# A change to a kernel

A Trainium2 kernel in raw Bass. Each change is traced through the code before it is run; then its result is given, and at the end why.

## The inputs

From the reference program:

~~~python
kernel_name = 'mk_macaron_d1_jaxref_r8_ff24c4'
~~~

The reference program's inputs, by name, type and shape:

~~~text
L0_attn_hidden_states: float32 [1, 2048, 256]
L0_attn_in_proj_w: float32 [256, 1344]
L0_attn_conv_w: float32 [768, 4]
L0_attn_conv_b: float32 [768]
L0_attn_A_log: float32 [64]
L0_attn_D: float32 [64]
L0_attn_dt_bias: float32 [64]
L0_attn_norm_w: float32 [512]
L0_attn_out_proj_w: float32 [512, 256]
L0_ffn_lut: float32 [16]
L0_ffn_gate_idx: int32 [688, 256]
L0_ffn_up_idx: int32 [688, 256]
L0_ffn_down_idx: int32 [256, 688]
~~~

## The kernel

This version passes the check below. Parts that the changes do not touch are left out, as marked.

~~~python
from contextlib import ExitStack
import concourse.bass as bass
from concourse import mybir
F32 = mybir.dt.float32
F32R = mybir.dt.float32r
I32 = mybir.dt.int32
ALU = mybir.AluOpType
ACT = mybir.ActivationFunctionType
P = 128
L = 2048
HID = 256
KC = HID // P
TILES = L // P
GT = 4
GROUPS = TILES // GT
GN = GT * P
FF = 688
FCH = 6
FLAST = FF - 5 * P
LUT = 16
INTER = 512
HEADS = 64
PD = INTER // HEADS
NS = 128
KCONV = 4
CONV = INTER + 2 * NS
PROJ = 2 * INTER + 2 * NS + HEADS
PCH = 11
# ... lines 29 to 31 left out
BLOCKS = L // Q
HG = 16
EPS = 1e-5
MUP_Z, MUP_X = 0.25, 0.5
GUC = 11
def split_mm(pe, out, w_hi, w_lo, x_hi, x_lo, start, stop):
# ... lines 38 to 44 stand in the diff
        gu_idx = sb("gu_idx", [P, GUC, HID], I32)
        dn_idx = sb("dn_idx", [P, 2, FF], I32)
        mask = [sb(f"mask{b}", [P, LUT, HID], F32R) for b in range(2)]
        lut = sb("lut_bc", [P, LUT])
        lut_h, lut_l = sb("lut_h", [P, LUT], F32R), sb("lut_l", [P, LUT], F32R)
        diag = sb("diag", [P, LUT, 2, P], F32R)
        win_raw = sb("win_raw", [P, KC, PROJ])
        wout_raw = sb("wout_raw", [P, 4, HID])
        bank = [ctx.enter_context(nc.psum_tensor(f"look{b}", [P, 2, 2, P], F32)) for b in range(2)]
        idx_pad, gate_in, up_in, mix_in, down_in, lut_in, x_in, small_in, win_in, wout_in = map(sem, (
            "idx_pad", "gate_in", "up_in", "mix_in", "down_in", "lut_in", "x_in", "small_in", "win_in", "wout_in"))
        lut_ok, diag_ok, mask_ok, prod_ok, evac_ok, zeroed, split_hi, wout_s, split_lo, ident_ok = map(sem, (
            "lut_ok", "diag_ok", "mask_ok", "prod_ok", "evac_ok", "zeroed", "split_hi", "wout_s", "split_lo",
            "ident_ok"))
# ... lines 59 to 76 stand in the diff
                sp.dma_start(T["conv_b"][:, :], A["conv_b"].rearrange("(k p) -> p k", p=P)).then_inc(small_in, 16)
                sp.dma_start(T["conv_w"][:, :, :], A["conv_w"].rearrange("(k p) j -> p k j", p=P)
                             ).then_inc(small_in, 16)
                for half in range(2):
                    r = slice(HEADS * half, HEADS * half + HEADS)
                    sp.dma_start(T["a_log"][r, :], A["A_log"].unsqueeze(1)).then_inc(small_in, 16)
                    sp.dma_start(T["dt_b"][r, :], A["dt_bias"].unsqueeze(1)).then_inc(small_in, 16)
                for hh in range(HG):
                    sp.dma_start(T["d_ch"][PD * hh:PD * hh + PD, :],
                                 A["D"].rearrange("(g h) -> h g", h=HG)[hh:hh + 1, :].broadcast_to([PD, 4])
                                 ).then_inc(small_in, 16)
            sp.wait_ge(x_in, 16)
            sp.wait_ge(small_in, 16 * (7 + HG))
        @block.gpsimd
        def _(pool):
            pool.memset(T["ident"][:, :], 0.0).then_inc(ident_ok, 1)
            pool.wait_ge(ident_ok, 1)
            pool.affine_select(out=T["ident"][:, :], in_=T["ident"][:, :], compare_op=ALU.not_equal, fill=1.0,
                               base=0, pattern=[[-1, P]], channel_multiplier=1).then_inc(ident_ok, 1)
            pool.memset(gu_idx[:, GUC - 1, :], LUT).then_inc(idx_pad, 1)
            pool.memset(T["ones"][:, :], 1.0)
# ... lines 98 to 103 stand in the diff
                               ALU.subtract)
            pool.tensor_tensor(win[:, 1, :, PCH - 1, HEADS:P], win_raw[:, :, PROJ - HEADS:PROJ],
                               win[:, 0, :, PCH - 1, HEADS:P].bitcast(F32), ALU.subtract)
            pool.wait_ge(split_hi, 3)
            pool.tensor_tensor(wout[:, 1, :, :], wout_raw[:, :, :], wout[:, 0, :, :].bitcast(F32), ALU.subtract)
        @block.vector
        def _(dve):
# ... lines 111 to 116 left out
            for k in range(LUT):
                for hl, part in enumerate((lut_h, lut_l)):
                    dve.tensor_scalar(diag[:, k, hl, :], T["ident"][:, :], part[:, k:k + 1].bitcast(F32), None,
                                      ALU.mult).then_inc(diag_ok, 1)
            def masks(b, src, n, unit):
                dve.wait_ge(prod_ok, unit + 1)
                for k in range(LUT):
# ... lines 124 to 132 stand in the diff
            masks(0, gu_idx[:, GUC - 1, :], HID, GUC - 1)
# ... lines 134 to 148 stand in the diff
                for n, (dst, rows) in enumerate(squares):
# ... lines 150 to 156 stand in the diff
            evac(0, GUC - 1, [(wgu[:, :, kc, GUC - 1, :], P) for kc in range(KC)])
            act.wait_ge(zeroed, 2)
            for n, (m, _, _, fs) in enumerate(DOWN):
                evac((GUC + n) % 2, GUC + n, [(wd[0:rows, :, f, P * m:P * m + P], rows) for f, rows in fs])
            act.wait_ge(wout_in, 16)
            act.wait_ge(small_in, 16 * (7 + HG))
            for k in range(4):
                act.activation(wout_raw[:, k, :], wout_raw[:, k, :], ACT.Copy,
                               scale=T["norm_w"][:, k:k + 1]).then_inc(wout_s, 1)
            act.wait_ge(wout_s, 4)
            act.activation(wout[:, 0, :, :], wout_raw[:, :, :], ACT.Copy).then_inc(split_hi, 1)
        @block.tensor
        def _(pe):
            pe.wait_ge(diag_ok, 2 * LUT)
            def lookup(b, unit):
                pe.wait_ge(evac_ok, unit + 1)
                for n in range(2):
                    for k in range(LUT):
                        if n == 0 and k % 4 == 0:
                            pe.wait_ge(mask_ok, unit * LUT + k + 4)
# ... lines 177 to 190 stand in the diff
        self.mv = sb("mv", [P, GT, 2])
# ... lines 192 to 255 stand in the diff
        gate = [ps(f"gate{b}", [P, GN]) for b in range(2)]
        up = [ps(f"up{b}", [P, GN]) for b in range(2)]
        down = [ps(f"down{b}", [P, 2, HID]) for b in range(2)]
        gate_ok, up_ok, silu_ok, h_ok, h_hi, h_lo = map(sem, ("gate_ok", "up_ok", "silu_ok", "h_ok", "h_hi", "h_lo"))
        down_ok, res_ok, hz, stored = map(sem, ("down_ok", "res_ok", "hz", "stored"))
        wgu, wd, x_res = T["wgu"], T["wd"], T["x_res"]
        xflat = x_res[:, :, :].rearrange("p t c -> p (t c)")
        PAIRS = GT // 2
        block = ctx.enter_context(nc.Block())
        def rows(c):
# ... lines 266 to 276 stand in the diff
                    dve.wait_ge(silu_ok, g * FCH + c + 1)
                    if c < FCH - 1:
                        dve.wait_ge(up_ok, g * (FCH - 1) + c + 1)
                        other = up[c % 2][:, :]
                    else:
                        other = gate[c % 2][64:64 + r, :]
                    dve.tensor_tensor(h[0:r, :], sg[c % 2][0:r, :], other, ALU.mult).then_inc(h_ok, 1)
                    dve.wait_ge(h_hi, g * FCH + c + 1)
                    dve.tensor_tensor(hT[0:r, 1, c, :], h[0:r, :], hT[0:r, 0, c, :].bitcast(F32),
                                      ALU.subtract).then_inc(h_lo, 1)
                    if ahead and c == 0:
                        norm.dve_stats(dve, g + 1)
                    if ahead and c == 2:
                        norm.dve_xn(dve, g + 1)
                    dve.wait_ge(h_lo, g * FCH + c + 1)
                if ahead:
                    norm.dve_lo(dve, g + 1)
                for j in range(PAIRS):
                    dve.wait_ge(down_ok, g * PAIRS + j + 1)
# ... lines 296 to 312 stand in the diff
                    act.wait_ge(gate_ok, g * FCH + c + 1)
                    act.activation(sg[c % 2][0:r, :], gate[c % 2][0:r, :], ACT.Silu).then_inc(silu_ok, 1)
                    act.wait_ge(h_ok, g * FCH + c + 3)
# ... lines 316 to 327 stand in the diff
                    pe.wait_ge(h_ok, g * FCH + c + 1)
                    parts = [(gate[c % 2], c, gate_ok), (up[c % 2], 5 + c, up_ok)] if c < FCH - 1 \
                        else [(gate[c % 2], GUC - 1, gate_ok)]
                    for bank, wc, done in parts:
                        for kc in range(KC):
# ... lines 333 to 354 stand in the diff
                for name in ("wgu", "wd"):
                    chip = T[name][tuple([slice(None)] * len(T[name].shape))].bitcast(F32)
                    sp.dma_start(T[name + "_dram"], chip).then_inc(stored, 16)
                sp.wait_ge(stored, 32)
            else:
                dst = out[0].rearrange("(t p) c -> p t c", p=P)
                for g in range(GROUPS):
# ... lines 362 to 372 stand in the diff
        bank = [ctx.enter_context(nc.psum_tensor(f"pj{b}", [P, GN], F32)) for b in range(4)]
        mm_ok, ev_ok, carry_v, carry_p, tap_v, tap_p = map(sem, ("mm_ok", "ev_ok", "carry_v", "carry_p", "tap_v", "tap_p"))
        w_ok, prod_ok, seen = map(sem, ("w_ok", "prod_ok", "seen"))
        win, cv, zs = T["win"], T["cv"], T["zs"]
        cw, cb = T["conv_w"], T["conv_b"]
        ORDER = (10, 8, 9, 4, 5, 6, 7, 0, 1, 2, 3)
        V_CH, P_CH = (0, 1, 2, 3), (4, 5)
        EV_FREE = 3
        block = ctx.enter_context(nc.Block())
        def evacuated(g, place):
            return g * PCH + (place + 1 + EV_FREE)
        @block.vector
# ... lines 385 to 398 stand in the diff
                    dst = cv[:, c, bass.ds(g * GN, GN)]
                    for k in range(HALO):
                        if k:
                            dve.wait_ge(tap_v, g * (HALO * len(V_CH)) + n)
                        dve.scalar_tensor_tensor(dst, pre[:, c, k:k + GN], cw[:, c, k:k + 1], dst,
                                                 ALU.mult, ALU.add).then_inc(tap_v, 1)
# ... lines 405 to 412 stand in the diff
        @block.gpsimd
# ... lines 414 to 424 stand in the diff
                    after(ev_ok, evacuated(g, ORDER.index(4 + c)))
                    for k in range(HALO):
                        if n or j:
                            after(tap_p, g * (HALO * len(P_CH)) + n)
                        pool.tensor_scalar(prod[:, :], pre[:, c, k:k + GN], cw[:, c, k:k + 1], None,
                                           ALU.mult).then_inc(prod_ok, 1)
                        n += 1
                        after(prod_ok, g * (HALO * len(P_CH)) + n)
# ... lines 433 to 446 stand in the diff
                    src = bank[place % 4][:, :]
                    if c < 4:
                        act.activation(zs[:, c, bass.ds(g * GN, GN)], src, ACT.Silu, scale=MUP_Z).then_inc(ev_ok, 1)
                    elif c < 4 + XCH:
                        x = c - 4
                        if x in V_CH:
                            act.wait_ge(carry_v, g * len(V_CH) + V_CH.index(x) + 1)
                        else:
                            act.wait_ge(carry_p, g * len(P_CH) + P_CH.index(x) + 1)
                        act.activation(pre[:, x, HALO:HALO + GN], src, ACT.Copy)
                        act.activation(cv[:, x, bass.ds(g * GN, GN)], src, ACT.Identity, scale=cw[:, x, HALO:HALO + 1],
                                       bias=cb[:, x:x + 1]).then_inc(ev_ok, 1)
# ... lines 459 to 470 stand in the diff
                    last_user = place - 4 if place >= 4 else PCH - 4 + (place + 1) % 4 - PCH
                    pe.wait_ge(ev_ok, g * PCH + max(last_user + 1 + EV_FREE, 1))
                    for kc in range(KC):
# ... lines 474 to 480 stand in the diff
            over_groups(pe, body)
def build_decay(nc, T):
    with ExitStack() as ctx:
        sb = lambda n, s, d=F32: ctx.enter_context(nc.sbuf_tensor(n, s, d))
        sem = lambda n: ctx.enter_context(nc.semaphore(n))
        H = L // 2
# ... lines 487 to 489 left out
        A = sb("A_neg", [P, 1])
# ... lines 491 to 493 left out
        pt_dt = ctx.enter_context(nc.psum_tensor("pt_dt", [P, HT, 2, HEADS], F32))
        pt_cp = ctx.enter_context(nc.psum_tensor("pt_cp", [P, HT, 2, HEADS], F32))
        pt_d = ctx.enter_context(nc.psum_tensor("pt_d", [HB, P], F32))
        abs_ok, exp_ok, ln_ok, eA_ok, a_ok, u_ok, nd_ok, s_ok, dt_ok, A_ok = map(sem, (
            "abs_ok", "exp_ok", "ln_ok", "eA_ok", "a_ok", "u_ok", "nd_ok", "s_ok", "dt_ok", "A_ok"))
        a0_ok, az_ok, cp_ok, dend_ok, dendT_ok, zero_ok, dma_ok = map(sem, (
            "a0_ok", "az_ok", "cp_ok", "dend_ok", "dendT_ok", "zero_ok", "dma_ok"))
        tr_d, tr_dt, tr_cp = map(sem, ("tr_d", "tr_dt", "tr_cp"))
        halves = [(k, slice(HEADS * k, HEADS * k + HEADS)) for k in range(2)]
        raw = T["dt_raw"]
        block = ctx.enter_context(nc.Block())
        def store_a(eng, k, r):
            eng.wait_ge(az_ok, 1)
            eng.dma_start(T["a_dram"].rearrange("b h i -> h b i")[:, HB * k:HB * k + HB, :],
                          a[r, :].rearrange("h (b i) -> h b i", i=Q)).then_inc(dma_ok, 16)
        @block.vector
        def _(dve):
# ... lines 511 to 515 left out
            dve.tensor_scalar(A[:, :], eA[:, :], -1.0, None, ALU.mult).then_inc(A_ok, 1)
# ... lines 517 to 541 left out
        def _(act):
# ... lines 543 to 551 left out
            act.activation(a[:, :], dt[:, :], ACT.Exp, scale=A[:, 0:1]).then_inc(a_ok, 1)
            store_a(act, *halves[1])
            act.wait_ge(tr_dt, 1)
            act.activation(T["dt_tok"][:, :, :].rearrange("p (k t) h -> p k t h", k=2),
                           pt_dt[:, :, :, :].rearrange("p t k h -> p k t h"), ACT.Copy)
            act.wait_ge(tr_cp, 1)
            for b in range(NB // 2, NB):
                for q in range(4):
                    act.activation(
                        T["cp_g"][Q * q:Q * q + Q, :, b, :].rearrange("p (k t) h -> p k t h", k=2),
                        pt_cp[Q * b:Q * b + Q, :, :, HG * q:HG * q + HG].rearrange("p t k h -> p k t h"), ACT.Copy)
# ... lines 563 to 566 left out
        def _(pe):
            pe.wait_ge(dt_ok, 2)
            for t in range(HT):
                last = pe.transpose(pt_dt[:, t, :, :].rearrange("p k h -> p (k h)"), dt[:, P * t:P * t + P],
                                    T["ident"][:, :])
            last.then_inc(tr_dt, 1)
            pe.wait_ge(cp_ok, 1)
            for t in range(HT):
                last = pe.transpose(pt_cp[:, t, :, :].rearrange("p k h -> p (k h)"), cp[:, P * t:P * t + P],
                                    T["ident"][:, :])
            last.then_inc(tr_cp, 1)
# ... lines 578 to 580 left out
        def _(sp):
            store_a(sp, *halves[0])
            sp.wait_ge(dendT_ok, 1)
            sp.dma_start(T["dend_dram"].rearrange("(k b) h -> b k h", k=2),
                         dendT[:, :].rearrange("b (k h) -> b k h", k=2)).then_inc(dma_ok, 16)
            sp.wait_ge(dma_ok, 48)
def build_scan(nc, T):
    with ExitStack() as ctx:
        sb = lambda n, s, d=F32: ctx.enter_context(nc.sbuf_tensor(n, s, d))
        ps = lambda n, s: ctx.enter_context(nc.psum_tensor(n, s, F32))
        sem = lambda n: ctx.enter_context(nc.semaphore(n))
        HI = HEADS * Q
        d0 = [sb(f"d0_{b}", [P, HI]) for b in range(2)]
        dend = [sb(f"dend_{b}", [P, NB, HEADS]) for b in range(2)]
        eye_q = sb("eye_q", [P, HG * Q])
        lmat = sb("lmat", [P, HEADS, Q])
        mmat = sb("mmat", [P, HEADS, Q])
        xbd = sb("xbd", [P, HEADS, NB, PD])
        xT = [sb(f"xs_{b}", [P, 4, P]) for b in range(4)]
# ... lines 600 to 612 left out
        ytr, outp = ps("ytr", [P, NB, P]), ps("outp", [P, HID])
        names = ("scan_ok", "smul_ok", "xs_ok", "bc_ok", "tr_ok", "gs_ok", "bm_ok", "xdt_ok", "xbd_ok", "xr_ok",
                 "m_ok", "new_ok", "add_ok", "yint_ok", "intra_ok", "yi_ok", "y_ok", "ytr_ok", "yf_ok", "sq_ok",
                 "u_ok", "uhi_ok", "ulo_ok", "red_ok", "ss_ok", "ve_ok", "rs_ok", "out_ok", "res_ok", "set_ok",
                 "eye_ok")
        s = {n: sem("c_" + n) for n in names}
        d0_in = [sem(f"d0_in{b}") for b in range(2)]
        dend_in = [sem(f"dend_in{b}") for b in range(2)]
        loaded = sem("ffn_loaded")
        FREE = dict(scan_ok=2, smul_ok=8, m_ok=2, yint_ok=2, new_ok=4, intra_ok=1, xdt_ok=1, bm_ok=4, gs_ok=1,
                    add_ok=2, y_ok=1, yf_ok=16, res_ok=1, xbd_ok=4, ytr_ok=1, sq_ok=1, uhi_ok=1, ss_ok=1,
                    out_ok=1, u_ok=1, ulo_ok=1, red_ok=1, ve_ok=2)
        PER = dict(smul_ok=4, new_ok=4, bm_ok=4, add_ok=4, xbd_ok=4, yf_ok=4)
        cv, zs, x_res, wout = T["cv"], T["zs"], T["x_res"], T["wout"]
# ... lines 627 to 630 left out
        def count(name, tile, after=0, part=0):
            i, c = tile
            per = PER.get(name, 1)
            base = FREE.get(name, 0) + (part if part else per)
            return times((i, c + after), per) + base
        def wait(eng, name, tile, after=0, part=0):
            value = count(name, tile, after, part)
            if tile[0] is not None or value > 0:
                eng.wait_ge(s[name], value)
# ... lines 640 to 651 left out
        def _(sp):
            with sp.Fori(0, TILES // 4) as i:
                for c in range(4):
                    tile = (i, c)
                    wait(sp, "scan_ok", tile, -2)
                    for b in range(NB):
                        src = T["a_dram"].rearrange("b h i -> b (h i)")[bass.ds(i * 16 + c * 4 + b, 1), :]
                        sp.dma_start(d0[c % 2][Q * b:Q * b + Q, :], src.broadcast_to([Q, HI])).then_inc(d0_in[c % 2], 16)
                    wait(sp, "smul_ok", tile, -2)
                    src = T["dend_dram"].rearrange("(t b) h -> t (b h)", b=NB)[bass.ds(i * 4 + c, 1), :]
                    sp.dma_start(dend[c % 2][:, :, :].rearrange("p b h -> p (b h)"),
                                 src.broadcast_to([P, NB * HEADS])).then_inc(dend_in[c % 2], 16)
            wait(sp, "xs_ok", (None, TILES - 1))
            wait(sp, "bc_ok", (None, TILES - 1))
            for name in ("wgu", "wd"):
                chip = T[name][tuple([slice(None)] * len(T[name].shape))].bitcast(F32)
                sp.dma_start(chip, T[name + "_dram"]).then_inc(loaded, 16)
            sp.wait_ge(loaded, 32)
        @block.scalar
        def _(act):
# ... lines 672 to 677 left out
            def silus(n):
                tok = bass.ds(times(n, P), P)
                wait(act, "yf_ok", n, -4)
                act.activation(xT[n[1] % 4][:, :, :], cv[:, 0:4, tok], ACT.Silu).then_inc(s["xs_ok"], 1)
                wait(act, "yint_ok", n, -4)
                act.activation(bc[n[1] % 4][:, :, :], cv[:, 4:6, tok], ACT.Silu).then_inc(s["bc_ok"], 1)
            def step(c, i, do_a, do_b, do_c):
                a, z = (i, c), (i, c - 2)
                if do_a:
                    wait(act, "tr_ok", a)
                    wait(act, "m_ok", a, -2)
                    act.activation(gs[c % 2][:, :], BG[:, NS:NS + Q], ACT.Copy).then_inc(s["gs_ok"], 1)
                    wait(act, "new_ok", a, -2)
                    for b in range(NB):
                        r = slice(Q * b, Q * b + Q)
                        act.activation(bm[c % 2][r, b, :], BG[r, 0:NS], ACT.Copy).then_inc(s["bm_ok"], 1)
# ... lines 694 to 713 left out
        def _(dve):
# ... lines 715 to 730 left out
            def step(c, i, do_a, do_b, do_c):
                a, b_, z = (i, c), (i, c - 1), (i, c - 2)
                if do_a:
# ... lines 734 to 737 left out
                    dve.tensor_tensor(xdt[:, :].rearrange("p (h d) -> p h d", d=PD),
                                      X[:, :].rearrange("p (h d) -> p h d", d=PD),
                                      dt.unsqueeze(2).broadcast_to([P, HEADS, PD]), ALU.mult).then_inc(s["xdt_ok"], 1)
                if do_c:
# ... lines 742 to 752 left out
                    dve.tensor_tensor(u[:, :].rearrange("p (g t) -> p g t", g=4),
                                      yf[:, :].rearrange("p (g t) -> p g t", g=4),
                                      zs[:, :, bass.ds(times(z, P), P)], ALU.mult).then_inc(s["u_ok"], 1)
# ... lines 756 to 775 left out
                if do_c:
                    wait(dve, "ss_ok", z)
                    dve.tensor_scalar(ve[:, :], BG[:, NS + Q:NS + Q + 1], 1.0 / INTER, EPS, ALU.mult, ALU.add
                                      ).then_inc(s["ve_ok"], 1)
# ... lines 780 to 783 left out
                if do_a:
# ... lines 785 to 787 left out
                    dve.tensor_tensor(xr[:, :].rearrange("p (h d) -> p h d", d=PD),
                                      xdt[:, :].rearrange("p (h d) -> p h d", d=PD),
                                      lmat[:, :, Q - 1:Q].broadcast_to([P, HEADS, PD]), ALU.mult
                                      ).then_inc(s["xr_ok"], 1)
                if do_b:
                    wait(dve, "yint_ok", b_)
                    wait(dve, "ytr_ok", b_, -1)
                    cp = T["cp_g"][:, :, :, :].rearrange("p t b h -> p (t b h)")[:, bass.ds(times(b_, HEADS), HEADS)]
                    dve.tensor_tensor(y[:, :].rearrange("p (h d) -> p h d", d=PD),
                                      yint[:, :, :].rearrange("p b (h d) -> p (b h) d", d=PD),
                                      cp.unsqueeze(2).broadcast_to([P, HEADS, PD]), ALU.mult).then_inc(s["yi_ok"], 1)
# ... lines 799 to 802 left out
                if do_c:
                    wait(dve, "out_ok", z)
                    wait(dve, "rs_ok", z)
                    xt = x_res[:, :, :].rearrange("p t c -> p (t c)")[:, bass.ds(times(z, HID), HID)]
                    dve.scalar_tensor_tensor(xt, outp[:, :], rstd[:, 0:1], xt, ALU.mult, ALU.add
                                             ).then_inc(s["res_ok"], 1)
            pipeline(dve, step)
        @block.gpsimd
        def _(pool):
# ... lines 812 to 818 left out
            for b in range(NB):
                part = eye_q[Q * b:Q * b + Q, :].rearrange("p (h i) -> p h i", i=Q)
                ins = pool.affine_select(out=part, in_=part, compare_op=ALU.not_equal, fill=1.0, base=0,
                                         pattern=[[0, HG], [-1, Q]], channel_multiplier=1)
            ins.then_inc(s["eye_ok"], 1)
            def step(c, i, do_a, do_b, do_c):
                a, b_, z = (i, c), (i, c - 1), (i, c - 2)
                if do_b:
                    pool.wait_ge(dend_in[(c - 1) % 2], half(b_) * 16)
                    for b in range(NB):
                        wait(pool, "add_ok", b_, 0, b) if b else wait(pool, "add_ok", b_, -1)
                        src = s0[(c - 1) % 2][:, :] if b == 0 else s123[:, b - 1, :]
                        pool.tensor_tensor(tmp[:, :].rearrange("p (h d) -> p h d", d=PD),
                                           src.rearrange("p (h d) -> p h d", d=PD),
                                           dend[(c - 1) % 2][:, b, :].unsqueeze(2).broadcast_to([P, HEADS, PD]),
                                           ALU.mult).then_inc(s["smul_ok"], 1)
                if do_c:
                    wait(pool, "ve_ok", z)
                    wait(pool, "res_ok", z, -1)
                    pool.tensor_tensor(rstd[:, :], ve[:, :], T["m_half"][:, 0:1], ALU.pow).then_inc(s["rs_ok"], 1)
                if do_a:
# ... lines 840 to 842 left out
                    pool.tensor_tensor(mmat[:, :, :], lmat[:, :, :],
                                       gs[c % 2][:, :].unsqueeze(1).broadcast_to([P, HEADS, Q]), ALU.mult
# ... lines 845 to 847 left out
        def _(pe):
# ... lines 849 to 861 left out
            def step(c, i, do_a, do_b, do_c):
                a, b_, z = (i, c), (i, c - 1), (i, c - 2)
                if do_a:
                    wait(pe, "xs_ok", a)
                    wait(pe, "xdt_ok", a, -1)
                    for g in range(4):
                        pe.transpose(X[:, P * g:P * g + P], xT[c % 4][:, g, :], T["ident"][:, :])
# ... lines 869 to 871 left out
                    wait(pe, "ve_ok", a, -3)
                    pe.transpose(BG[:, 0:NS], bc[c % 4][:, 0, :], T["ident"][:, :])
                    for b in range(NB):
                        r = slice(Q * b, Q * b + Q)
# ... lines 876 to 910 left out
                if do_c:
                    wait(pe, "ulo_ok", z)
                    wait(pe, "res_ok", z, -1)
                    for k in range(4):
                        ins = split_mm(pe, outp[:, :], uh[:, 0, k, :], uh[:, 1, k, :], wout[:, 0, k, :],
# ... lines 916 to 918 left out
def build(nc, A, out):
    T = {}
    for name, shape, dt in (("a_dram", (BLOCKS, HEADS, Q), F32), ("dend_dram", (BLOCKS, HEADS), F32),
                            ("wgu_dram", (P, 2, KC, GUC, P), F32), ("wd_dram", (P, 2, FCH, HID), F32)):
        T[name] = nc.dram_tensor(name, shape, dt, kind="Internal").ap()
    with ExitStack() as base:
        def put(stack, *tensors, side="left"):
            for name, shape, *dt in tensors:
                T[name] = stack.enter_context(nc.sbuf_tensor(f"{name}_{len(T)}", shape, (dt or [F32])[0], side=side))
        put(base, ("x_res", [P, TILES, HID]), ("wout", [P, 2, 4, HID], F32R), ("ident", [P, P]), ("ones", [P, 1]),
            ("m_half", [P, GT]), ("norm_w", [P, 4]), ("conv_b", [P, XCH]), ("conv_w", [P, XCH, KCONV]),
# ... lines 930 to 954 stand in the diff
            down="L0_ffn_down_idx")
def kernel(**inputs):
    import numpy as _np
    import concourse.bacc as _bacc
    from concourse.bass_utils import run_bass_kernel_spmd as _run
    nc = _bacc.Bacc("TRN2", target_bir_lowering=False, num_devices=1)
    arrays, args = {}, {}
    for short, name in _INS.items():
        a = _np.ascontiguousarray(inputs[name])
        arrays[f"in_{short}"] = a
        args[short] = nc.dram_tensor(f"in_{short}", a.shape, mybir.dt.from_np(a.dtype), kind="ExternalInput").ap()
    out = nc.dram_tensor("out_0", (1, L, HID), F32, kind="ExternalOutput").ap()
    build(nc, args, out)
    return _run(nc, [arrays], core_ids=[0]).results[0]["out_0"]
~~~

## The check

Each version is built for the chip and then run in the instruction-level simulator with its race detector on. The run must end, and the outputs must be finite and agree with the reference within bounds. A version can fail by a data race, a semaphore race, a deadlock, NaN or inf, wrong values, a read of memory that it has not written, or a refusal by the build. The simulator fills memory that was never written with NaN and refuses most reads of bytes that still belong to an earlier tile.

## Change 1, to the kernel above

~~~diff
--- before.py
+++ after.py
@@ -38,7 +38,7 @@
     pe.matmul(out, w_hi, x_hi, start=start, stop=False)
     pe.matmul(out, w_hi, x_lo, start=False, stop=False)
     return pe.matmul(out, w_lo, x_hi, start=False, stop=stop)
-def build_weights(nc, T, A):
+def build_weights(nc, T, A, norm):
     with ExitStack() as ctx:
         sb = lambda n, s, d=F32: ctx.enter_context(nc.sbuf_tensor(n, s, d))
         sem = lambda n: ctx.enter_context(nc.semaphore(n))
@@ -59,18 +59,23 @@
         win, wout, wgu, wd = T["win"], T["wout"], T["wgu"], T["wd"]
         DOWN = [(m, 2 * P * j, min(2 * P, FF - 2 * P * j), [(f, min(P, FF - P * f)) for f in (2 * j, 2 * j + 1)])
                 for m in range(2) for j in range(FCH // 2)]
+        x0_in, *first_in = map(sem, ("x0_in", "first_in0", "first_in1"))
+        x_in_dram = A["x"][0].rearrange("(t p) c -> p t c", p=P)
         block = ctx.enter_context(nc.Block())
         @block.sync
         def _(sp):
             sp.dma_start(lut[:, :], A["lut"].unsqueeze(0).broadcast_to([P, LUT])).then_inc(lut_in, 16)
-            sp.dma_start(gu_idx[:, 0:5, :], A["gate"][0:5 * P, :].rearrange("(c p) h -> p c h", p=P)
+            for c in range(2):
+                sp.dma_start(gu_idx[:, c, :], A["gate"][c * P:c * P + P, :]).then_inc(first_in[c], 16)
+            sp.dma_start(gu_idx[:, 2:5, :], A["gate"][2 * P:5 * P, :].rearrange("(c p) h -> p c h", p=P)
                          ).then_inc(gate_in, 16)
+            sp.dma_start(T["x_res"][:, 0:GT, :], x_in_dram[:, 0:GT, :]).then_inc(x0_in, 16)
             sp.wait_ge(idx_pad, 1)
             sp.dma_start(gu_idx[0:FLAST, 10, :], A["gate"][5 * P:FF, :]).then_inc(mix_in, 16)
             sp.dma_start(gu_idx[64:64 + FLAST, 10, :], A["up"][5 * P:FF, :]).then_inc(mix_in, 16)
             sp.dma_start(dn_idx[:, :, :], A["down"].rearrange("(c p) f -> p c f", p=P)).then_inc(down_in, 16)
             sp.dma_start(win_raw[:, :, :], A["in_w"].rearrange("(k p) n -> p k n", p=P)).then_inc(win_in, 16)
-            sp.dma_start(T["x_res"][:, :, :], A["x"][0].rearrange("(t p) c -> p t c", p=P)).then_inc(x_in, 16)
+            sp.dma_start(T["x_res"][:, GT:, :], x_in_dram[:, GT:, :]).then_inc(x_in, 16)
             sp.dma_start(wout_raw[:, :, :], A["out_w"].rearrange("(k p) n -> p k n", p=P)).then_inc(wout_in, 16)
             with nc.allow_non_contiguous_dma(reason="per-channel vectors, small"):
                 sp.dma_start(T["norm_w"][:, :], A["norm_w"].rearrange("(k p) -> p k", p=P)).then_inc(small_in, 16)
@@ -98,6 +103,7 @@
             pool.memset(T["m_half"][:, :], -0.5)
             for hl in range(2):
                 pool.memset(wd[:, hl, FCH - 1, :].bitcast(F32), 0.0).then_inc(zeroed, 1)
+            norm.pool_rstd(pool, 0)
             pool.wait_ge(split_hi, 2)
             pool.tensor_tensor(win[:, 1, :, :, :].rearrange("p k c n -> p k (c n)")[:, :, 0:PROJ], win_raw[:, :, :],
                                win[:, 0, :, :, :].rearrange("p k c n -> p k (c n)")[:, :, 0:PROJ].bitcast(F32),
@@ -124,9 +130,16 @@
                     dve.tensor_scalar(mask[b][:, k, 0:n], src, float(k), None, ALU.is_equal).then_inc(mask_ok, 1)
             dve.sem_inc(prod_ok, 2)
             gu = gu_idx[:, :, :].rearrange("p c h -> p (c h)")
+            for unit in range(2):
+                dve.wait_ge(first_in[unit], 16)
+                masks(unit, gu_idx[:, unit, :], HID, unit)
             dve.wait_ge(gate_in, 16)
             dve.wait_ge(up_in, 16)
-            with dve.Fori(0, GUC // 2) as i:
+            dve.wait_ge(x0_in, 16)
+            norm.dve_start(dve)
+            norm.dve_stats(dve, 0)
+            norm.dve_xn(dve, 0)
+            with dve.Fori(1, GUC // 2) as i:
                 for b in range(2):
                     masks(b, gu[:, bass.ds(i * (2 * HID) + b * HID, HID)], HID, i * 2 + b)
             dve.wait_ge(mix_in, 32)
@@ -134,15 +147,17 @@
             dve.wait_ge(down_in, 16)
             for n, (m, f0, cols, _) in enumerate(DOWN):
                 masks((GUC + n) % 2, dn_idx[:, m, f0:f0 + cols], cols, GUC + n)
+            norm.dve_lo(dve, 0)
         @block.scalar
         def _(act):
             act.dma_start(gu_idx[:, 5:10, :], A["up"][0:5 * P, :].rearrange("(c p) h -> p c h", p=P)
                           ).then_inc(up_in, 16)
-            act.wait_ge(win_in, 16)
-            act.activation(win[:, 0, :, :, :].rearrange("p k c n -> p k (c n)")[:, :, 0:PROJ], win_raw[:, :, :],
-                           ACT.Copy).then_inc(split_hi, 1)
-            act.activation(win[:, 0, :, PCH - 1, HEADS:P], win_raw[:, :, PROJ - HEADS:PROJ], ACT.Copy
-                           ).then_inc(split_hi, 1)
+            def win_hi():
+                act.wait_ge(win_in, 16)
+                act.activation(win[:, 0, :, :, :].rearrange("p k c n -> p k (c n)")[:, :, 0:PROJ], win_raw[:, :, :],
+                               ACT.Copy).then_inc(split_hi, 1)
+                act.activation(win[:, 0, :, PCH - 1, HEADS:P], win_raw[:, :, PROJ - HEADS:PROJ], ACT.Copy
+                               ).then_inc(split_hi, 1)
             act.sem_inc(evac_ok, 2)
             def evac(b, unit, squares):
                 act.wait_ge(prod_ok, unit + 3)
@@ -150,7 +165,11 @@
                     ins = act.activation(dst, bank[b][0:rows, n, :, :], ACT.Copy)
                 ins.then_inc(evac_ok, 1)
             gu = wgu[:, :, :, :, :].rearrange("p l k c n -> p l k (c n)")
-            with act.Fori(0, GUC // 2) as i:
+            for unit in range(2):
+                evac(unit, unit, [(wgu[:, :, kc, unit, :], P) for kc in range(KC)])
+            norm.act_hi(act, 0)
+            win_hi()
+            with act.Fori(1, GUC // 2) as i:
                 for b in range(2):
                     cols = bass.ds(i * (2 * P) + b * P, P)
                     evac(b, i * 2 + b, [(gu[:, :, kc, cols], P) for kc in range(KC)])
@@ -177,14 +196,17 @@
                         ins = pe.matmul(bank[b][:, n, :, :], mask[b][:, k, P * n:P * n + P], diag[:, k, :, :],
                                         start=k == 0, stop=k == LUT - 1)
                 ins.then_inc(prod_ok, 1)
-            with pe.Fori(0, GUC // 2) as i:
+            for unit in range(2):
+                lookup(unit, unit)
+            norm.pe_transpose(pe, 0)
+            with pe.Fori(1, GUC // 2) as i:
                 for b in range(2):
                     lookup(b, i * 2 + b)
             for unit in range(GUC - 1, GUC + len(DOWN)):
                 lookup(unit % 2, unit)
 class Norm:
-    def __init__(self, nc, ctx, T, tag):
-        sb = lambda n, s, d=F32: ctx.enter_context(nc.sbuf_tensor(tag + n, s, d))
+    def __init__(self, nc, ctx, T, tag, side="left"):
+        sb = lambda n, s, d=F32: ctx.enter_context(nc.sbuf_tensor(tag + n, s, d, side=side))
         sem = lambda n: ctx.enter_context(nc.semaphore(tag + n))
         self.T = T
         self.stats = sb("stats", [P, GT, 6])
@@ -192,64 +214,68 @@
         self.ve = sb("ve", [P, GT])
         self.rstd = sb("rstd", [P, GT])
         self.xn = sb("xn", [P, GT, HID])
-        self.xT = sb("xT", [P, 2, KC, GN], F32R)
+        self.xT = sb("xT", [P, 2, KC, L], F32R)
+        self.base = 0
         self.pt = [ctx.enter_context(nc.psum_tensor(f"{tag}pt{k}", [P, GN], F32)) for k in range(KC)]
         self.stat_ok, self.mv_ok, self.ve_ok, self.rstd_ok = map(sem, ("stat_ok", "mv_ok", "ve_ok", "rstd_ok"))
         self.xn_ok, self.pt_ok, self.hi_ok, self.lo_ok = map(sem, ("xn_ok", "pt_ok", "hi_ok", "lo_ok"))
         self.stat_seen = sem("stat_seen")
     def rows(self, g, t):
+        g = g % GROUPS if isinstance(g, int) else g
         x = self.T["x_res"][:, :, :].rearrange("p t c -> p (t c)")
         return x[:, bass.ds(g * (GT * HID) + t * HID, HID)]
+    def tokens(self, g):
+        return bass.ds((g % GROUPS if isinstance(g, int) else g) * GN, GN)
     def dve_start(self, dve):
         dve.sem_inc(self.lo_ok, KC)
         dve.sem_inc(self.pt_ok, 1)
     def dve_stats(self, dve, g):
         for t in range(GT):
             dve.bn_stats(self.stats[:, t, :], self.rows(g, t)).then_inc(self.stat_ok, 1)
-        dve.wait_ge(self.stat_ok, g * GT + GT)
+        dve.wait_ge(self.stat_ok, (g + self.base) * GT + GT)
         dve.sem_inc(self.stat_seen, 1)
         for t in range(GT):
             dve.bn_aggr(self.mv[:, t, :], self.stats[:, t, :]).then_inc(self.mv_ok, 1)
-        dve.wait_ge(self.mv_ok, g * GT + GT)
+        dve.wait_ge(self.mv_ok, (g + self.base) * GT + GT)
         dve.tensor_scalar(self.ve[:, :], self.mv[:, :, 1], EPS, None, ALU.add).then_inc(self.ve_ok, 1)
     def pool_rstd(self, pool, g):
-        pool.wait_ge(self.ve_ok, g + 1)
+        pool.wait_ge(self.ve_ok, g + self.base + 1)
         pool.tensor_tensor(self.rstd[:, :], self.ve[:, :], self.T["m_half"][:, 0:GT], ALU.pow).then_inc(self.rstd_ok, 1)
     def dve_xn(self, dve, g):
-        dve.wait_ge(self.rstd_ok, g + 1)
-        dve.wait_ge(self.pt_ok, g + 1)
+        dve.wait_ge(self.rstd_ok, g + self.base + 1)
+        dve.wait_ge(self.pt_ok, g + self.base + 1)
         for t in range(GT):
             dve.tensor_scalar(self.xn[:, t, :], self.rows(g, t), self.mv[:, t, 0:1], self.rstd[:, t:t + 1],
                               ALU.subtract, ALU.mult).then_inc(self.xn_ok, 1)
     def pe_transpose(self, pe, g):
-        pe.wait_ge(self.xn_ok, g * GT + GT)
-        pe.wait_ge(self.lo_ok, g * KC + KC)
+        pe.wait_ge(self.xn_ok, (g + self.base) * GT + GT)
+        pe.wait_ge(self.lo_ok, (g + self.base) * KC + KC)
         for kc in range(KC):
             for t in range(GT):
                 last = pe.transpose(self.pt[kc][:, P * t:P * t + P], self.xn[:, t, P * kc:P * kc + P],
                                     self.T["ident"][:, :])
         last.then_inc(self.pt_ok, 1)
     def act_hi(self, act, g):
-        act.wait_ge(self.pt_ok, g + 2)
+        act.wait_ge(self.pt_ok, g + self.base + 2)
         for kc in range(KC):
-            act.activation(self.xT[:, 0, kc, :], self.pt[kc][:, :], ACT.Copy).then_inc(self.hi_ok, 1)
+            act.activation(self.xT[:, 0, kc, self.tokens(g)], self.pt[kc][:, :], ACT.Copy).then_inc(self.hi_ok, 1)
     def dve_lo(self, dve, g):
         for kc in range(KC):
-            dve.wait_ge(self.hi_ok, g * KC + kc + 1)
-            dve.tensor_tensor(self.xT[:, 1, kc, :], self.pt[kc][:, :], self.xT[:, 0, kc, :].bitcast(F32),
+            dve.wait_ge(self.hi_ok, (g + self.base) * KC + kc + 1)
+            dve.tensor_tensor(self.xT[:, 1, kc, self.tokens(g)], self.pt[kc][:, :], self.xT[:, 0, kc, self.tokens(g)].bitcast(F32),
                               ALU.subtract).then_inc(self.lo_ok, 1)
     def pe_ready(self, pe, g, kc):
-        pe.wait_ge(self.lo_ok, g * KC + kc + 1 + KC)
-def over_groups(eng, body):
+        pe.wait_ge(self.lo_ok, (g + self.base) * KC + kc + 1 + KC)
+def over_groups(eng, body, last_too=False):
     with eng.Fori(0, GROUPS - 1) as g:
         body(g, True)
-    body(GROUPS - 1, False)
-def build_ffn(nc, T, tag, out=None):
+    body(GROUPS - 1, last_too)
+def build_ffn(nc, T, tag, norm, out=None):
     with ExitStack() as ctx:
         sb = lambda n, s, d=F32: ctx.enter_context(nc.sbuf_tensor(tag + n, s, d))
         ps = lambda n, s: ctx.enter_context(nc.psum_tensor(tag + n, s, F32))
         sem = lambda n: ctx.enter_context(nc.semaphore(tag + n))
-        norm = Norm(nc, ctx, T, tag)
+        first = out is None
         hT = sb("hT", [P, 2, FCH, GN], F32R)
         sg = [sb(f"sg{b}", [P, GN]) for b in range(2)]
         h = sb("h", [P, GN])
@@ -266,11 +292,12 @@
             return P if c < FCH - 1 else FLAST
         @block.vector
         def _(dve):
-            norm.dve_start(dve)
             dve.sem_inc(h_ok, 2)
-            norm.dve_stats(dve, 0)
-            norm.dve_xn(dve, 0)
-            norm.dve_lo(dve, 0)
+            if not first:
+                norm.dve_start(dve)
+                norm.dve_stats(dve, 0)
+                norm.dve_xn(dve, 0)
+                norm.dve_lo(dve, 0)
             def body(g, ahead):
                 for c in range(FCH):
                     r = rows(c)
@@ -296,17 +323,22 @@
                     xt = xflat[:, bass.ds(g * (GT * HID) + j * (2 * HID), 2 * HID)]
                     dve.scalar_tensor_tensor(xt, down[j][:, :, :].rearrange("p t c -> p (t c)"), 0.5, xt,
                                              ALU.mult, ALU.add).then_inc(res_ok, 1)
-            over_groups(dve, body)
+            over_groups(dve, body, first)
         @block.gpsimd
         def _(pool):
             pool.memset(hT[:, 0, FCH - 1, :].bitcast(F32), 0.0).then_inc(hz, 1)
             pool.memset(hT[:, 1, FCH - 1, :].bitcast(F32), 0.0).then_inc(hz, 1)
-            with pool.Fori(0, GROUPS) as g:
-                norm.pool_rstd(pool, g)
+            if not first:
+                norm.pool_rstd(pool, 0)
+            with pool.Fori(0, GROUPS - 1) as g:
+                norm.pool_rstd(pool, g + 1)
+            if first:
+                norm.pool_rstd(pool, GROUPS)
         @block.scalar
         def _(act):
             act.wait_ge(hz, 2)
-            norm.act_hi(act, 0)
+            if not first:
+                norm.act_hi(act, 0)
             def body(g, ahead):
                 for c in range(FCH):
                     r = rows(c)
@@ -316,12 +348,13 @@
                     act.activation(hT[0:r, 0, c, :], h[0:r, :], ACT.Copy).then_inc(h_hi, 1)
                 if ahead:
                     norm.act_hi(act, g + 1)
-            over_groups(act, body)
+            over_groups(act, body, first)
         @block.tensor
         def _(pe):
             pe.sem_inc(res_ok, PAIRS)
             pe.wait_ge(hz, 2)
-            norm.pe_transpose(pe, 0)
+            if not first:
+                norm.pe_transpose(pe, 0)
             x_hi, x_lo = norm.xT[:, 0], norm.xT[:, 1]
             def body(g, ahead):
                 for c in range(FCH):
@@ -333,22 +366,22 @@
                             if wc == 0:
                                 norm.pe_ready(pe, g, kc)
                             last = split_mm(pe, bank[:, :], wgu[:, 0, kc, wc, :], wgu[:, 1, kc, wc, :],
-                                            x_hi[:, kc, :], x_lo[:, kc, :], kc == 0, kc == KC - 1)
+                                            x_hi[:, kc, norm.tokens(g)], x_lo[:, kc, norm.tokens(g)],
+                                            kc == 0, kc == KC - 1)
                         last.then_inc(done, 1)
                 if ahead:
                     norm.pe_transpose(pe, g + 1)
-                for t in range(GT):
-                    if t % 2 == 0:
-                        pe.wait_ge(res_ok, g * PAIRS + t // 2 + 1)
-                    for c in range(FCH):
-                        if t == 0:
-                            pe.wait_ge(h_lo, g * FCH + c + 1)
-                        last = split_mm(pe, down[t // 2][:, t % 2, :], hT[:, 0, c, P * t:P * t + P],
-                                        hT[:, 1, c, P * t:P * t + P], wd[:, 0, c, :], wd[:, 1, c, :],
-                                        c == 0, c == FCH - 1)
-                    if t % 2:
-                        last.then_inc(down_ok, 1)
-            over_groups(pe, body)
+                for j in range(PAIRS):
+                    pe.wait_ge(res_ok, g * PAIRS + j + 1)
+                    for t, chunks in ((0, range(FCH - 1)), (1, range(FCH - 1)), (0, (FCH - 1,)), (1, (FCH - 1,))):
+                        tok = slice(P * (2 * j + t), P * (2 * j + t) + P)
+                        for c in chunks:
+                            if j == 0 and t == 0:
+                                pe.wait_ge(h_lo, g * FCH + c + 1)
+                            last = split_mm(pe, down[j][:, t, :], hT[:, 0, c, tok], hT[:, 1, c, tok],
+                                            wd[:, 0, c, :], wd[:, 1, c, :], c == 0, c == FCH - 1)
+                    last.then_inc(down_ok, 1)
+            over_groups(pe, body, first)
         @block.sync
         def _(sp):
             if out is None:
@@ -362,11 +395,11 @@
                     sp.wait_ge(res_ok, (g + 2) * PAIRS)
                     sp.dma_start(dst[:, g * GT:g * GT + GT, :], x_res[:, g * GT:g * GT + GT, :]).then_inc(stored, 16)
                 sp.wait_ge(stored, 16 * GROUPS)
-def build_in_proj(nc, T):
+def build_in_proj(nc, T, norm):
     with ExitStack() as ctx:
         sb = lambda n, s, d=F32: ctx.enter_context(nc.sbuf_tensor(n, s, d))
         sem = lambda n: ctx.enter_context(nc.semaphore(n))
-        norm = Norm(nc, ctx, T, "m_")
+        norm.base = GROUPS
         HALO = KCONV - 1
         pre = sb("pre", [P, XCH, HALO + GN])
         prod = sb("prod", [P, GN])
@@ -385,14 +418,11 @@
         def _(dve):
             dve.tensor_scalar(cw[:, :, :], cw[:, :, :], MUP_X, None, ALU.mult).then_inc(w_ok, 1)
             dve.memset(pre[:, 0:len(V_CH), 0:HALO], 0.0).then_inc(carry_v, len(V_CH))
-            norm.dve_start(dve)
-            norm.dve_stats(dve, 0)
-            norm.dve_xn(dve, 0)
-            norm.dve_lo(dve, 0)
             dve.wait_ge(w_ok, 1)
             def body(g, ahead):
                 if ahead:
                     norm.dve_stats(dve, g + 1)
+                    norm.dve_xn(dve, g + 1)
                 n = 0
                 for c in V_CH:
                     dve.wait_ge(ev_ok, evacuated(g, ORDER.index(4 + c)))
@@ -405,8 +435,6 @@
                         n += 1
                     dve.wait_ge(tap_v, g * (HALO * len(V_CH)) + n)
                     dve.tensor_copy(pre[:, c, 0:HALO], pre[:, c, GN:GN + HALO]).then_inc(carry_v, 1)
-                    if ahead and c == 0:
-                        norm.dve_xn(dve, g + 1)
                 if ahead:
                     norm.dve_lo(dve, g + 1)
             over_groups(dve, body)
@@ -414,11 +442,12 @@
         def _(pool):
             pool.memset(pre[:, len(V_CH):XCH, 0:HALO], 0.0).then_inc(carry_p, len(P_CH))
             pool.wait_ge(w_ok, 1)
-            norm.pool_rstd(pool, 0)
             def after(sem, value):
                 pool.wait_ge(sem, value)
                 pool.sem_inc(seen, 1)
             def body(g, ahead):
+                if ahead:
+                    norm.pool_rstd(pool, g + 1)
                 n = 0
                 for j, c in enumerate(P_CH):
                     dst = cv[:, c, bass.ds(g * GN, GN)]
@@ -433,14 +462,11 @@
                         pool.tensor_tensor(dst, dst, prod[:, :], ALU.add).then_inc(tap_p, 1)
                     after(tap_p, g * (HALO * len(P_CH)) + n)
                     pool.tensor_copy(pre[:, c, 0:HALO], pre[:, c, GN:GN + HALO]).then_inc(carry_p, 1)
-                    if ahead and j == 0:
-                        norm.pool_rstd(pool, g + 1)
             over_groups(pool, body)
         @block.scalar
         def _(act):
             act.sem_inc(ev_ok, EV_FREE)
             act.wait_ge(w_ok, 1)
-            norm.act_hi(act, 0)
             def body(g, ahead):
                 for place, c in enumerate(ORDER):
                     act.wait_ge(mm_ok, g * PCH + place + 1)
@@ -459,12 +485,11 @@
                     else:
                         act.activation(T["dt_raw"][:, bass.ds(g * GN, GN)], src, ACT.Identity,
                                        bias=T["dt_b"][:, 0:1]).then_inc(ev_ok, 1)
-                if ahead:
-                    norm.act_hi(act, g + 1)
+                    if ahead and place == 8:
+                        norm.act_hi(act, g + 1)
             over_groups(act, body)
         @block.tensor
         def _(pe):
-            norm.pe_transpose(pe, 0)
             x_hi, x_lo = norm.xT[:, 0], norm.xT[:, 1]
             def body(g, ahead):
                 for place, c in enumerate(ORDER):
@@ -474,7 +499,7 @@
                         if place == 0:
                             norm.pe_ready(pe, g, kc)
                         last = split_mm(pe, bank[place % 4][:, :], win[:, 0, kc, c, :], win[:, 1, kc, c, :],
-                                        x_hi[:, kc, :], x_lo[:, kc, :], kc == 0, kc == KC - 1)
+                                        x_hi[:, kc, norm.tokens(g)], x_lo[:, kc, norm.tokens(g)], kc == 0, kc == KC - 1)
                     last.then_inc(mm_ok, 1)
                     if ahead and place == 6:
                         norm.pe_transpose(pe, g + 1)
@@ -930,25 +955,26 @@
             ("a_log", [P, 1]), ("dt_b", [P, 1]), ("d_ch", [P, 4]))
         ffn_w = (("wgu", [P, 2, KC, GUC, P], F32R), ("wd", [P, 2, FCH, HID], F32R))
         with ExitStack() as win_s:
+            norm = Norm(nc, win_s, T, "n1_", side="right")
             put(win_s, ("win", [P, 2, KC, PCH, P], F32R), side="right")
             with ExitStack() as ffn1:
                 put(ffn1, *ffn_w)
-                build_weights(nc, T, A)
-                build_ffn(nc, T, "f1_")
+                build_weights(nc, T, A, norm)
+                build_ffn(nc, T, "f1_", norm)
             mamba = ExitStack()
             put(mamba, ("cv", [P, XCH, L]), ("zs", [P, 4, L]), ("dt_tok", [P, TILES, HEADS]),
                 ("cp_g", [P, TILES, NB, HG]))
             raw = ExitStack()
             put(raw, ("dt_raw", [P, L]))
-            build_in_proj(nc, T)
+            build_in_proj(nc, T, norm)
         build_decay(nc, T)
         raw.close()
         build_scan(nc, T)
         mamba.close()
         with ExitStack() as ffn2:
             for name, shape, dt in ffn_w:
-                again = ffn2.enter_context(nc.sbuf_tensor(name + "_again", shape, dt))
-            build_ffn(nc, T, "f2_", out)
+                ffn2.enter_context(nc.sbuf_tensor(name + "_again", shape, dt))
+            build_ffn(nc, T, "f2_", Norm(nc, ffn2, T, "n2_"), out)
 _INS = dict(x="L0_attn_hidden_states", in_w="L0_attn_in_proj_w", conv_w="L0_attn_conv_w", conv_b="L0_attn_conv_b",
             A_log="L0_attn_A_log", D="L0_attn_D", dt_bias="L0_attn_dt_bias", norm_w="L0_attn_norm_w",
             out_w="L0_attn_out_proj_w", lut="L0_ffn_lut", gate="L0_ffn_gate_idx", up="L0_ffn_up_idx",
~~~

### Trace

1. Diff, in order.
   - `build_weights` gains `norm`, sems `x0_in`, `first_in0/1` and an `x_in_dram` view. The gate load splits into chunks 0, 1 and 2:5; the x load splits into tiles 0:4 and 4:16.
   - Pool gains `norm.pool_rstd(pool, 0)`. DVE peels units 0 and 1, runs norm group 0, and `Fori` starts at 1. ACT and PE are peeled likewise, and ACT's win split moves later.
   - `Norm`: a `side`, `xT` widened to L columns, `base`, `tokens`, modulo rows.
   - `over_groups` gets `last_too`; FFN 1 also makes group 4 (tokens of group 0, after the residual).
   - FFN PE: the down loop is reordered into `(0, 0..4), (1, 0..4), (0, 5), (1, 5)` per bank `down[j]`.
   - `build_in_proj` uses the shared norm with base 4; xn, rstd and act_hi move. `build` makes one Norm on the right side, and another for FFN 2.

2. SBUF in the weights block. x_res 16384, wout 8192, ident 512; wgu 22528, wd 12288; win 22528; xT 2·2·2048·4 = 32768; xn 4096; gu_idx 11264, dn_idx 5504, masks 32768, diag 16384, win_raw 10752, wout_raw 4096. The sum is about 200,100 bytes plus a few hundred. About 208 KiB (212,992) is usable, so it fits with more than 5 KiB to spare.

3. SBUF in in_proj. Base 25088, norm and win 59392, cv 49152, zs 32768, dt_tok and cp_g about 8192 (Q taken as 32, from `Q * q` over four quarters), dt_raw 8192, pre 12360, prod 2048: about 197,200. It fits. PSUM: FFN has gate 2 + up 2 + down 2 + pt 2 = 8 banks, the weights block 2 + 2, in_proj 4 + 2. None exceeds 8.

4. Peeled units. DVE unit 0 reads `gu_idx[:, 0, :]` after `first_in[0]` reaches 16, unit 1 after `first_in[1]`. `masks` waits prod_ok >= 1 and 2, met by the seed of 2. PE waits mask_ok 4..16, then 20..32; ACT waits prod_ok >= 3, 4, which PE's two units give. The loops go on with units 2..9, and chunks 2:5 and 5:10 are covered by `gate_in` and `up_in`. Counts agree.

5. Does group 0 of the norm close in the weights block? DVE waits x0_in, then stat_ok 4 and mv_ok 4, and gives ve_ok 1; Pool gives rstd_ok 1; dve_xn waits pt_ok >= 1 (seed). PE waits xn_ok 4 and lo_ok 2 (seed), and pt_ok becomes 2. ACT waits 2, gives hi_ok 2, and `win_hi` follows. DVE's `dve_lo` comes last, after all masks, and ACT has already passed its act_hi. Pool waits split_hi 2 only after rstd. No cycle.

6. Pool writes `T["m_half"]` by memset without an increment, and now reads it in the same block in `pool_rstd(pool, 0)`. Is the read ordered? The only wait between is ve_ok, whose printed chain runs DVE ← x0_in and first_in, none of which follows that memset; `zeroed` is waited by ACT alone. Two wd memsets stand between, and each Q7 core reads only the partitions it wrote, in its own order. The Trainium skill's GPSIMD page warns of reads of another core's partitions, which this is not. Whether the detector asks for a semaphore here is not decided by the printed lines, so this stays a possible race.

7. FFN 1 bodies. g=0: pe_ready waits lo_ok >= 3 and 4; lo_ok is 2 + 2 = 4. g=1: 5, 6, from dve_lo(1). g=3 with ahead True: group 4 waits stat_ok 20 = 5·4, rstd_ok 5, pt_ok 5 (seed 1 + four transposes), xn_ok 20, lo_ok 10, then act_hi waits pt_ok 6. Pool's loop makes 1..3, then `pool_rstd(pool, GROUPS)` makes 4. Counts agree.

8. Group 4 reads x_res group 0, written by DVE at the end of body 0. Body 1's PE waits res_ok >= 3 and 4 (seed 2 + those two), then increments down_ok, which DVE waits for. Ordered well before body 3. `act_hi(4)` overwrites xT columns 0..511, read by PE in body 0; ACT's later gate_ok waits follow those matmuls.

9. in_proj with base 4. pe_ready(0) waits lo_ok 11 and 12; 2 + 10 = 12 was reached. Body 0 makes group 1: stat_ok 24, ve_ok and rstd_ok 6, pt_ok >= 6 already true. PE after place 6 waits xn_ok 24 and lo_ok 12; pt_ok becomes 7, and ACT after place 8 waits 7. PE's places 7 and 8 need only earlier evacuations, which ACT makes before that wait. Pool's rstd at body start needs only DVE's stats, themselves at body start. Body 2 makes group 3; the last body makes none. No cycle, and xT columns are disjoint between group g's reads and g+1's writes.

10. The down loop. `down[j]` is `[P, 2, HID]` fp32 = 2048 bytes, one bank; t=0 holds columns 0..255 and t=1 columns 256..511, both on all 128 partitions. The old order finished t=0 (c 0..5) before t=1 began. The new order, j=0:
    - t=0, c=0: `start=c == 0` sets first_mm; c 1..4 accumulate, so columns 0..255 hold chunks 0..4 with bits set.
    - t=1, c=0: first_mm again, in the same bank and the same quadrants. The Trainium skill's PSUM page says this clears the bits of the whole 2 KiB bank on the quadrants written, whichever columns are written. So the bits of columns 0..255 are now clear, data kept.
    - t=0, c=5: split_mm's first matmul has start False (`c == 0` is false). Where the bit is clear it overwrites, so chunks 0..4 of t=0 are lost. Its other two matmuls then add to chunk 5 alone.
    - t=1, c=5: no clear came between, so it accumulates properly.

11. Does anything restore the t=0 sum? DVE waits down_ok, then `scalar_tensor_tensor(xt, down[j]..., 0.5, xt, ...)` adds the bank straight into x_res. No other writer of `down` exists. For j=1 and every g the same sequence runs. So in each pair the even token tile receives only FF rows 640..687 of 688 of the down product: tiles 0, 2, ..., 14 are wrong in FFN 1 and again in FFN 2.

12. Could the h_lo waits matter too? With j == 0, t == 0 and c 0..4, then c=5, each c is waited before t=0 uses it; t=1 reads chunks 0..4 after those waits and chunk 5 after t=0's. Order is sound; the only damage is the cleared bits.

13. Ranking. By the PSUM page the overwritten partial sum does not depend on the schedule and is finite, since all operands are written; an error of most of the down product in half the tokens goes far beyond rounding. The m_half read is only a possible report. The forecast is a run that ends with finite but wrong outputs.

Verdict before the run: it gives wrong values (chance of passing: 4 in 100).

### Result

The version failed with a data race.

~~~text
RaceCondition: Single-core race (core 0)
READ(m_half_8) without proper synchronization with prior op WRITE(m_half_8) which is Pool instruction #10, but this READ is only synchronized with Pool instructions through #7.
Prior Instruction I-98 :  PL Memset out=[dt.float32@m_half_8_set:[[4, 128], [1, 4]]] mode=Const constant=3204448256 
Current Instruction I-102 :  PL TensorTensor wait:S[n1_ve_ok]>=1 out=[dt.float32@n1_rstd_set:[[4, 128], [1, 4]]] in=[dt.float32@n1_ve_set:[[4, 128], [1, 4]], dt.float32@m_half_8_set:[[4, 128], [1, 4]]] op=AluOpType.pow  update:S[n1_rstd_ok]++1
~~~

## Trying a fix

Step 6 names this read: I-102's `pow` reads `m_half_8`, written by the memset I-98, Pool instruction #10, while `n1_ve_ok` orders Pool only through #7. A completion count on that memset, waited for before the read, would order it. Step 10's independent fault, the second bank clear, is mended too.

~~~diff
--- before.py
+++ after.py
@@ -60,5 +60,5 @@
         DOWN = [(m, 2 * P * j, min(2 * P, FF - 2 * P * j), [(f, min(P, FF - P * f)) for f in (2 * j, 2 * j + 1)])
                 for m in range(2) for j in range(FCH // 2)]
-        x0_in, *first_in = map(sem, ("x0_in", "first_in0", "first_in1"))
+        x0_in, half_ok, *first_in = map(sem, ("x0_in", "half_ok", "first_in0", "first_in1"))
         x_in_dram = A["x"][0].rearrange("(t p) c -> p t c", p=P)
         block = ctx.enter_context(nc.Block())
@@ -101,7 +101,8 @@
             pool.memset(gu_idx[:, GUC - 1, :], LUT).then_inc(idx_pad, 1)
             pool.memset(T["ones"][:, :], 1.0)
-            pool.memset(T["m_half"][:, :], -0.5)
+            pool.memset(T["m_half"][:, :], -0.5).then_inc(half_ok, 1)
             for hl in range(2):
                 pool.memset(wd[:, hl, FCH - 1, :].bitcast(F32), 0.0).then_inc(zeroed, 1)
+            pool.wait_ge(half_ok, 1)
             norm.pool_rstd(pool, 0)
             pool.wait_ge(split_hi, 2)
@@ -380,5 +381,5 @@
                                 pe.wait_ge(h_lo, g * FCH + c + 1)
                             last = split_mm(pe, down[j][:, t, :], hT[:, 0, c, tok], hT[:, 1, c, tok],
-                                            wd[:, 0, c, :], wd[:, 1, c, :], c == 0, c == FCH - 1)
+                                            wd[:, 0, c, :], wd[:, 1, c, :], t == 0 and c == 0, c == FCH - 1)
                     last.then_inc(down_ok, 1)
             over_groups(pe, body, first)
~~~

`half_ok` has one increment and one later wait, so it orders the memset before `pow` without a cycle. In each `down[j]` bank only the first matmul now clears bits; token tile 1 finds them clear, overwrites its own columns, and both sums then accumulate. The interleaving stays. The remaining risk is another race or count that the first stop hid, especially in the shared norm; a pass is likely. Chance of passing: 82 in 100.

The patched version stopped with an error in the simulator.

~~~text
RuntimeError: I-1494: start=False matmul into f1_down0 outside an open accumulation group in that PSUM bank (none started, already stopped, or the data belongs to another group): missing start=True?
~~~

### A second try, on top of the first

The first patch gave the right fault for the data race: the `m_half` report is gone. Its second edit fell short, and the new message is about that edit. It names I-1494, a start=False matmul into `f1_down0` outside an open group. The patched flag `t == 0 and c == 0` gives token tile 1 no start in the bank that it shares with tile 0, and the simulator refused it in this form. The changed flag `c == 0` opens tile 1 but clears tile 0's bits before chunk 5. The tuple that interleaves two tiles of one bank is therefore the fault. Each bank must finish tile 0 before tile 1 starts. Chunk 5 can still be put off by interleaving tile 0 of `down[0]` with tile 0 of `down[1]`, which are different banks.

~~~diff
--- before.py
+++ after.py
@@ -373,14 +373,16 @@
                 if ahead:
                     norm.pe_transpose(pe, g + 1)
-                for j in range(PAIRS):
-                    pe.wait_ge(res_ok, g * PAIRS + j + 1)
-                    for t, chunks in ((0, range(FCH - 1)), (1, range(FCH - 1)), (0, (FCH - 1,)), (1, (FCH - 1,))):
-                        tok = slice(P * (2 * j + t), P * (2 * j + t) + P)
-                        for c in chunks:
-                            if j == 0 and t == 0:
-                                pe.wait_ge(h_lo, g * FCH + c + 1)
-                            last = split_mm(pe, down[j][:, t, :], hT[:, 0, c, tok], hT[:, 1, c, tok],
-                                            wd[:, 0, c, :], wd[:, 1, c, :], t == 0 and c == 0, c == FCH - 1)
-                    last.then_inc(down_ok, 1)
+                pe.wait_ge(res_ok, g * PAIRS + PAIRS)
+                early, final = range(FCH - 1), (FCH - 1,)
+                for j, t, chunks in ((0, 0, early), (1, 0, early), (0, 0, final), (0, 1, range(FCH)),
+                                     (1, 0, final), (1, 1, range(FCH))):
+                    tok = slice(P * (2 * j + t), P * (2 * j + t) + P)
+                    for c in chunks:
+                        if j == 0 and t == 0:
+                            pe.wait_ge(h_lo, g * FCH + c + 1)
+                        last = split_mm(pe, down[j][:, t, :], hT[:, 0, c, tok], hT[:, 1, c, tok],
+                                        wd[:, 0, c, :], wd[:, 1, c, :], c == 0, c == FCH - 1)
+                    if t:
+                        last.then_inc(down_ok, 1)
             over_groups(pe, body, first)
         @block.sync
~~~

Every tile now opens its own group, and no other start falls in its bank before its stop. `down_ok` still rises twice per body. The single wait for `g * PAIRS + PAIRS` is met by the seed at g=0 and afterwards by the previous body, so it closes no cycle. Two groups are open at once, in different banks, and the message counts them per bank. A later hidden race in the shared norm remains the main risk. Chance of passing: 83 in 100.

The patched version passed the check.

The run confirms that both faults are gone together; it was not made on a chip. The new order of the groups puts the second clear after tile 0's stop, and `half_ok` adds the wait that the checker asks for. The `half_ok` pair was not tested alone, but the first run got past that read. The single `res_ok` wait adds slightly more order than needed: `down[0]` now also waits for the previous group's second residual. Within a bank, tile 1's early chunks no longer precede tile 0's last one. The first try did take away the second clear, but it left a matmul that the simulator refuses. The second try says more of that refusal than the message shows: the message offers three reasons and does not say which matmul I-1494 is. Tile 1 had no start of its own, but tile 0's chunk 5 also carried a stop before tile 1's chunk 5. One start and one stop for the whole bank was not tried, so it is not shown that each bank must finish tile 0 before tile 1 starts.

## Why change 1 failed

The deciding rule is the checker's, as the first message shows it: program order on Pool does not order a later read after a write. In the passing kernel the memset stood in `build_weights` and the printed readers in later blocks, so the block boundary likely ordered them.

The second fault has two rules. By the Trainium skill's PSUM page, a second start in a bank clears the bits of the sum still open there on the same quadrants. By the simulator's message, a matmul without start must belong to a group open in its bank. So two tiles of one bank cannot be interleaved with either pair of flags that was written here.

On a chip, both operands cover 128 partitions from the same start. The Trainium skill's GPSIMD page says that each core takes its share of the next instruction after finishing its own, and names reads of another core's partitions as the hazard. By that, only the checker objects here; no chip run shows it.

The trace in hindsight. Step 6 found the exact pair and the missing increment, then called the matter undecided by the printed lines, and step 13 ranked it as "only a possible report". It left open that same-core order might satisfy the detector. The same Pool block points the other way: `pool.memset(T["ident"][:, :], 0.0).then_inc(ident_ok, 1)` is followed by `pool.wait_ge(ident_ok, 1)` before a Pool instruction on the same partitions. `build_in_proj` does likewise with `after(prod_ok, ...)`. The read is also reached before any FFN matmul, so it should have ranked first. The forecast of step 13, a run that ends with wrong outputs, and the verdict were therefore false: the run stopped at the race.

Steps 10 and 11 stand by the skill's PSUM page. The race hid that fault, and the changed flags were never run past it, so no run shows the wrong values themselves. The first try's flag, which leaves tile 1 without a start, follows an idiom of that page for disjoint columns, yet the simulator refused it in this form, with tile 0's stop before tile 1's last chunk. In the patched version each tile's group stops before the next one in its bank starts.

To carry over. When a change moves a read of a Pool-written constant into the block that writes it, look for a wait before the read that reaches that write, directly or through other engines, even on the same engine. Under this checker, a read that nothing orders after the write but program order on Pool is a race. When it interleaves matmul groups, check that no start falls in the same bank and quadrant while another group there still has matmuls to come, and that under this check no matmul without start falls outside an open group.
